# A change to a kernel

A Trainium2 kernel in raw Bass for eight cores. Each change is traced through the code before it is run; then its result is given, and at the end why.

## The inputs

The reference program's inputs, by name, type and shape, before any split over the cores:

~~~text
r_num_features: float32 [2048, 13]
r_cat_features: int32 [2048, 26]
L0_rec_W_num: float32 [13, 64]
L0_rec_b_num: float32 [13, 64]
L0_rec_cat_tables: float32 [26, 1250, 64]
L0_rec_W_Q: float32 [3, 64, 64]
L0_rec_W_K: float32 [3, 64, 64]
L0_rec_W_V: float32 [3, 64, 64]
L0_rec_W_O: float32 [3, 64, 64]
L0_rec_W_Res: float32 [3, 64, 64]
L0_rec_W_final: float32 [1, 2496]
L0_rec_b_final: float32 [1]
~~~

## The kernel

This version passes the check below. Parts that the changes do not touch are left out, as marked.

~~~python
from contextlib import ExitStack
import concourse.bass as bass
from concourse import mybir
F32 = mybir.dt.float32
F32R = mybir.dt.float32r
I32 = mybir.dt.int32
U32 = mybir.dt.uint32
ALU = mybir.AluOpType
ACT = mybir.ActivationFunctionType
AX = mybir.AxisListType.X
B, NUM_NUM, NUM_CAT, VOCAB = 2048, 13, 26, 1250
E, L, H = 64, 3, 2
F = NUM_NUM + NUM_CAT
D = E // H
SCALE = float(D) ** -0.5
P = 128
CORES = 8
PER_CORE = B // CORES
J = 3
T = 2
G = 2
TOK = J * F
QROWS = T * F
GROUP = T * J
GROUPS = -(-PER_CORE // GROUP)
CHUNKS = -(-GROUPS // G)
PAIRS = CHUNKS // 2
COLS = CHUNKS * G * T
MAIN = 17
SAMPLES = G * J
MAIN_ROWS = MAIN * SAMPLES
REST_ROWS = (NUM_CAT - MAIN) * SAMPLES
REST_ODD = P // 2
REST_ALL = REST_ODD + REST_ROWS
CAT_COLS = MAIN_ROWS + REST_ROWS
NUM_ROWS = NUM_NUM * SAMPLES
MAIN_IDX, REST_IDX = CHUNKS * T, PAIRS * T
PARTS = -(-GROUPS * J // P)
ROWS = -(-GROUPS * J // PARTS)
AHEAD, PAST = 3, 4
STEPS = range(-AHEAD, CHUNKS + PAST)
def groups_in(c):
    return min(G, GROUPS - c * G)
def recsys_attention(nc, num, cat, tables, w_key, w_val, wres_t, w_fin, b_fin, out):
    with ExitStack() as ctx:
        def sb(name, shape, dt=F32):
            return ctx.enter_context(nc.sbuf_tensor(name, shape, dt))
        def bank(name):
            return ctx.enter_context(nc.psum_tensor(name, [P, 512], F32))
        def sem(name):
            return ctx.enter_context(nc.semaphore(name))
        def each_layer(name, layers=L):
            return [sem(f"{name}{n}") for n in range(layers)]
# ... lines 54 to 67 left out
        res_parts = [sb(f"res_{part}", [P, L - 1, T, E], F32R) for part in ("hi", "lo")]
        out_parts = [sb(f"out_{part}", [P, H, T, F], F32R) for part in ("hi", "lo")]
        fin_b = sb("fin_b", [ROWS, 1])
        ident = sb("ident", [P, P])
        same = sb("same", [P, J])
        halves = sb("halves", [P, T])
        idx = MAIN_IDX + REST_IDX
        cat_sb = sb("cat_sb", [P, idx + 2], I32)
        cat_all = sb("cat_all", [P, idx + 2])
        cat_f, main_base, rest_base = cat_all[:, 0:idx], cat_all[:, idx:idx + 1], cat_all[:, idx + 1:]
        neg_f = sb("neg_f", [P, idx])
        row_main = sb("row_main", [P, CHUNKS, T], U32)
        row_rest = sb("row_rest", [P, PAIRS, T], U32)
        num_in = sb("num_in", [NUM_ROWS, CHUNKS * T + 2 * E])
        num_sb, num_w, num_b = num_in[:, 0:CHUNKS * T], num_in[:, CHUNKS * T:CHUNKS * T + E], num_in[:, CHUNKS * T + E:]
        tok_main = sb("tok_main", [MAIN_ROWS, CHUNKS, T, E])
        tok_rest = sb("tok_rest", [REST_ALL, PAIRS, T, E])
        tok_num = sb("tok_num", [NUM_ROWS, 2, T, E])
        tok_mul = sb("tok_mul", [NUM_ROWS, T, E])
        x_hi = [sb(f"x_hi{n}", [P, G, TOK], F32R) for n in range(L)]
        x_lo = [sb(f"x_lo{n}", [P, G, TOK], F32R) for n in range(L)]
        x_diag = [sb(f"x_diag{n}", [P, G, J, T, F]) for n in range(L)]
        x_end = sb("x_end", [P, G, J, F])
        keys = [sb(f"keys{n}", [P, G, J, H, F]) for n in range(L)]
        vals = [sb(f"vals{n}", [TOK, G, T, H, E]) for n in range(L - 1)]
        probs = [sb(f"probs{n}", [QROWS, G, H, J, F]) for n in range(L)]
        top = [sb(f"top{n}", [QROWS, G, J, H]) for n in range(L)]
        den = [sb(f"den{n}", [QROWS, G, H, J]) for n in range(L)]
        inv = [sb(f"inv{n}", [QROWS, G, H, J]) for n in range(L)]
        mix = [sb(f"mix{n}", [TOK, G * H, J, T, F]) for n in range(L - 1)]
        worth = sb("worth", [QROWS, H, G, J, F])
        gain = sb("gain", [QROWS, H, G, J, F])
        skip = sb("skip", [P, G, J, F])
        num_h = sb("num_h", [QROWS, H, G, J])
        part_h = sb("part_h", [QROWS, H, G, J])
        partial = sb("partial", [QROWS, CHUNKS * G, J])
        partial_skip = sb("partial_skip", [P, CHUNKS * G, J])
        z, size, ez, y = [sb(name, [ROWS, PARTS * T]) for name in ("z", "size", "ez", "y")]
        ps_key, ps_s, ps_t = bank("ps_key"), bank("ps_s"), bank("ps_t")
        ps_val, ps_worth = bank("ps_val"), bank("ps_worth")
        ps_y = [bank(f"ps_y{n}") for n in range(L - 1)]
        ps_x = bank("ps_x")
        kq_loaded = sem("kq_loaded")
        vo_loaded = sem("vo_loaded")
        res_loaded = sem("res_loaded")
        num_loaded = sem("num_loaded")
        fin_loaded = sem("fin_loaded")
        cat_loaded = sem("cat_loaded")
        res_zeroed = sem("res_zeroed")
        blank = sem("blank")
        masks_made = sem("masks_made")
        key_prod = sem("key_prod")
        val_prod = sem("val_prod")
        out_prod = sem("out_prod")
# ... lines 122 to 126 left out
        parts_made = sem("parts_made")
        idx_step = sem("idx_step")
        mul_done = sem("mul_done")
        num_ready = sem("num_ready")
        main_in = [sem(f"main_in{k}") for k in range(4)]
        rest_in = [sem(f"rest_in{k}") for k in range(2)]
        x_turned = sem("x_turned")
# ... lines 134 to 158 left out
        y_step = sem("y_step")
        written = sem("written")
        tab_rows = tables.rearrange("c v e -> (c v) e")
        mix_t = ps_t[0:TOK, :].rearrange("p (n q) -> p n q", q=P)
        last_l = L - 1
        KEYS_MADE, VALS_MADE, RES_MADE, OUT_MADE = 1, 2, 3, 4
        def chunks_at(i):
            return [i - lag if 0 <= i - lag < CHUNKS else None for lag in range(-AHEAD, PAST + 1)]
        def even(ng):
            return ng * TOK + ng * TOK % 2
        with nc.Block() as block:
            @block.sync
            def _(sp):
                sp.dma_start(cat_sb[:], cat).then_inc(cat_loaded, 16)
                sp.dma_start(val_in[:], w_val).then_inc(vo_loaded, 16)
                sp.dma_start(fin_in[:], w_fin).then_inc(fin_loaded, 16)
                sp.wait_ge(res_zeroed, 1)
                for t in range(T):
                    sp.dma_start(res_w[E * t:E * (t + 1), :, t, :], wres_t.rearrange("l i o -> i l o")).then_inc(res_loaded, 16)
                sp.wait_ge(y_step, 6)
                sp.dma_start(out, y[:]).then_inc(written, 16)
                sp.wait_ge(written, 16)
            @block.gpsimd
            def _(pool):
                def gather_main(c, t):
                    if c >= 4:
                        pool.wait_ge(x_turned, c - 3)
                    pool.indirect_dma_start(
                        out=tok_main[:, c, t, :], out_offset=None, in_=tab_rows,
                        in_offset=bass.IndirectOffsetOnAxis(ap=row_main[0:MAIN_ROWS, c, t:t + 1], axis=0),
                    ).then_inc(main_in[c % 4], 16)
                def gather_rest(m, t):
                    if m >= 2:
                        pool.wait_ge(x_turned, 2 * m - 3)
                    pool.indirect_dma_start(
                        out=tok_rest[:, m, t, :], out_offset=None, in_=tab_rows,
                        in_offset=bass.IndirectOffsetOnAxis(ap=row_rest[0:REST_ALL, m, t:t + 1], axis=0),
                    ).then_inc(rest_in[m % 2], 16)
                def gather_next(i, k):
                    m, odd = (i + 3) // 2, (i + 3) % 2
                    if 1 <= m < PAIRS:
                        if odd == 0:
                            if k < 2:
                                gather_main(2 * m, k)
                            else:
                                gather_rest(m, 0)
                        elif k == 0:
                            gather_rest(m, 1)
                        else:
                            gather_main(2 * m + 1, k - 1)
                def multiply_numbers(c):
                    if c:
                        pool.wait_ge(num_ready, c)
                    nc.gpsimd.tensor_tensor(
                        tok_mul[:], num_w.unsqueeze(1).to_broadcast([NUM_ROWS, T, E]),
                        num_sb[:, c * T:(c + 1) * T].unsqueeze(2).to_broadcast([NUM_ROWS, T, E]),
                        ALU.mult).then_inc(mul_done, 1)
                def add_bias(c):
                    pool.wait_ge(mul_done, c + 1)
                    if c >= 2:
                        pool.wait_ge(x_turned, c - 1)
                    nc.gpsimd.tensor_tensor(tok_num[:, c % 2], tok_mul[:],
                                            num_b.unsqueeze(1).to_broadcast([NUM_ROWS, T, E]), ALU.add).then_inc(num_ready, 1)
                def multiply_skip(c):
                    pool.wait_ge(diag_ready[last_l], c + 1)
                    if c:
                        pool.wait_ge(skip_summed, c)
                    ng = groups_in(c)
                    nc.gpsimd.tensor_tensor(skip[:, 0:ng].rearrange("p g j f -> p (g j) f"),
                                            x_end[:, 0:ng].rearrange("p g j f -> p (g j) f"),
                                            skip_w[:].unsqueeze(1).to_broadcast([P, ng * J, F]), ALU.mult).then_inc(skip_ready, 1)
                def multiply_worth(c):
                    pool.wait_ge(val_ready[last_l], c + 1)
                    pool.wait_ge(exp_ready[last_l], c + 1)
                    if c:
                        pool.wait_ge(num_done, c)
                    ng = groups_in(c)
                    nc.gpsimd.tensor_tensor(gain[:, :, 0:ng].rearrange("p h g j k -> p h g (j k)"),
                                            probs[last_l][:, 0:ng].rearrange("p g h j k -> p h g (j k)"),
                                            worth[:, :, 0:ng].rearrange("p h g j k -> p h g (j k)"), ALU.mult).then_inc(gain_ready, 1)
                nc.gpsimd.memset(res_w[:], 0.0).then_inc(res_zeroed, 1)
                nc.gpsimd.memset(ident[:], 0.0)
                nc.gpsimd.memset(same[:], 1.0).then_inc(blank, 1)
                pool.wait_ge(blank, 1)
                nc.gpsimd.affine_select(out=ident[:], in_=ident[:], compare_op=ALU.not_equal, fill=1.0, base=0,
                                        pattern=[[-1, P]], channel_multiplier=1)
                nc.gpsimd.affine_select(out=same[:], in_=same[:], compare_op=ALU.is_ge, fill=0.0, base=0,
                                        pattern=[[-F, J]], channel_multiplier=1).then_inc(blank, 1)
                pool.wait_ge(blank, 2)
                nc.gpsimd.affine_select(out=same[:], in_=same[:], compare_op=ALU.is_ge, fill=0.0, base=F - 1,
                                        pattern=[[F, J]], channel_multiplier=-1)
                for x in x_diag:
                    last = nc.gpsimd.memset(x[:], 0.0)
                last.then_inc(masks_made, 1)
                pool.wait_ge(idx_step, 5)
                for t in range(T):
                    gather_main(0, t)
                pool.wait_ge(idx_step, 6)
                for t in range(T):
                    gather_rest(0, t)
                pool.wait_ge(num_loaded, 16)
                multiply_numbers(0)
                add_bias(0)
                for t in range(T):
                    gather_main(1, t)
                for i in STEPS:
# ... lines 265 to 272 left out
                    if this is not None:
                        pool.wait_ge(sub_ready[0], this + 1)
                    gather_next(i, 2)
                    if past2 is not None:
                        multiply_worth(past2)
                for k in range(4):
                    pool.wait_ge(main_in[k], 16 * T * len(range(k, CHUNKS, 4)))
                for k in range(2):
                    pool.wait_ge(rest_in[k], 16 * T * len(range(k, PAIRS, 2)))
            @block.tensor
            def _(pe):
                def turn(c):
                    m, rest = c // 2, slice(c % 2 * REST_ODD, c % 2 * REST_ODD + REST_ROWS)
                    pe.wait_ge(main_in[c % 4], 16 * T * (c // 4 + 1))
                    pe.wait_ge(rest_in[m % 2], 16 * T * (m // 2 + 1))
                    pe.wait_ge(num_ready, c + 1)
                    if c:
                        pe.wait_ge(diag_ready[0], c)
                    nc.tensor.transpose(ps_x[:, 0:MAIN_ROWS], tok_main[:, c].rearrange("p t e -> p (t e)"),
                                        ident[0:MAIN_ROWS, 0:MAIN_ROWS])
                    nc.tensor.transpose(ps_x[:, MAIN_ROWS:CAT_COLS], tok_rest[rest, m].rearrange("p t e -> p (t e)"),
                                        ident[rest, rest])
                    nc.tensor.transpose(ps_x[:, CAT_COLS:CAT_COLS + NUM_ROWS], tok_num[:, c % 2].rearrange("p t e -> p (t e)"),
                                        ident[0:NUM_ROWS, 0:NUM_ROWS]).then_inc(x_turned, 1)
                def by_parts(out, w_parts, x_parts, stop=True):
                    for k, (w, x) in enumerate(((0, 0), (0, 1), (1, 0))):
                        last = nc.tensor.matmul(out, w_parts[w], x_parts[x], start=(k == 0), stop=(stop and k == 2), skip_group_check=True)
                    return last
                def flat(parts, *at):
                    names = "abcd"[:len(parts[0].shape) - 1 - len(at)]
                    return [x[(slice(None), *at)].rearrange(f"p {' '.join(names)} -> p ({' '.join(names)})") for x in parts]
                def x_parts(n, ng):
                    return [x[:].rearrange("p g x -> p (g x)")[:, 0:even(ng)] for x in (x_hi[n], x_lo[n])]
                def project_keys(n, c):
                    ng = groups_in(c)
                    high, low = x_parts(n, ng)
                    pe.wait_ge(hi_ready[n], c + 1)
# ... lines 310 to 318 left out
                def project_values(n, c):
                    for g in range(groups_in(c)):
                        last = by_parts(ps_val[0:TOK, g * T * H * E:(g + 1) * T * H * E], (x_hi[n][:, g, :], x_lo[n][:, g, :]),
                                        flat(val_parts, n))
                    last.then_inc(val_done[n], 1)
                def project_worth(c):
                    ng = groups_in(c)
                    for h in range(H):
                        last = by_parts(ps_worth[0:QROWS, h * G * TOK:h * G * TOK + even(ng)], flat(out_parts, h), x_parts(last_l, ng))
                    last.then_inc(val_done[last_l], 1)
                def turn_probs(n, c):
                    for g in range(groups_in(c)):
                        for h in range(H):
                            k = (g * H + h) * P
                            last = nc.tensor.transpose(ps_t[0:TOK, k:k + QROWS], probs[n][:, g, h, :, :].rearrange("p j k -> p (j k)"),
                                                       ident[0:QROWS, 0:QROWS])
                    last.then_inc(t_done[n], 1)
                def score(n, c):
                    for g in range(groups_in(c)):
                        for j in range(J):
                            k = (g * J + j) * H * F
                            last = nc.tensor.matmul(ps_s[0:QROWS, k:k + H * F], x_diag[n][:, g, j, :, :].rearrange("p t q -> p (t q)"),
                                                    keys[n][:, g, j, :, :].rearrange("p h k -> p (h k)"),
                                                    start=True, stop=True, skip_group_check=True)
                    last.then_inc(s_done[n], 1)
                def skip_into(n, c):
                    ng = groups_in(c)
                    by_parts(ps_y[n][:, 0:even(ng)], flat(res_parts, n), x_parts(n, ng), stop=False)
                def mix_values(n, c):
                    for g in range(groups_in(c)):
                        for h in range(H):
                            for t in range(T):
                                last = nc.tensor.matmul(ps_y[n][E * t:E * (t + 1), g * TOK:(g + 1) * TOK], vals[n][:, g, t, h, :],
                                                        mix[n][:, g * H + h, :, t, :],
                                                        start=False, stop=(h == H - 1), skip_group_check=True)
                    last.then_inc(y_done[n], 1)
                def wait(s, count):
                    if count > 0:
                        pe.wait_ge(s, count)
# ... lines 358 to 365 left out
                for h, ps in enumerate((ps_val, ps_worth)):
# ... lines 367 to 370 left out
                    nc.tensor.matmul(ps[0:E, (L - 1) * E:L * E], wo_sb[rows, L - 1, :], wv_sb[rows, L - 1, 0, :],
                                     start=True, stop=True, skip_group_check=True).then_inc(val_prod, 1)
                pe.wait_ge(masks_made, 1)
                turn(0)
# ... lines 375 to 379 left out
                nc.tensor.matmul(ps_s[:, H * F:(H + 1) * F], wres_sb, fin_w,
                                 start=True, stop=True, skip_group_check=True).then_inc(out_prod, 1)
                keys_taken = values_taken = turned_taken = (None, 0)
                scores_taken = (out_kept, 1)
                for i in STEPS:
# ... lines 385 to 451 left out
                    if this is not None:
                        pe.wait_ge(val_ready[0], this + 1)
                        pe.wait_ge(mix_ready[0], this + 1)
                        mix_values(0, this)
                pe.wait_ge(fin_done, CHUNKS)
                pe.wait_ge(diag_ready[0], CHUNKS)
                for part in range(PARTS):
                    rows = slice(part * ROWS, (part + 1) * ROWS)
                    for x, ones in ((partial, same[0:QROWS, 0:T]), (partial_skip, halves[:])):
                        last = nc.tensor.matmul(ps_x[0:ROWS, part * T:(part + 1) * T], x[:].rearrange("p s j -> p (s j)")[:, rows], ones,
                                                start=(x is partial), stop=(x is partial_skip), skip_group_check=True)
                last.then_inc(z_done, 1)
            @block.scalar
            def _(act):
                def copy(to, of):
                    return nc.scalar.activation(to, of, ACT.Copy)
                def tokens(ng, rows):
                    return ps_x[rows, 0:G * TOK].rearrange("p (f g j) -> p g j f", g=G, j=J)[:, 0:ng]
                def sums(n, ng, rows):
                    return ps_y[n - 1][rows, 0:ng * TOK].rearrange("p (g j f) -> p g j f", g=ng, j=J)
                def take_high(n, ng, x):
                    copy(x_hi[n][:, 0:ng].rearrange("p g (j f) -> p g j f", j=J), x).then_inc(hi_ready[n], 1)
                def take_halves(n, ng, xs):
                    for t, x in enumerate(xs):
                        last = copy(x_diag[n][E * t:E * (t + 1), 0:ng, :, t, :], x)
                    last.then_inc(diag_ready[n], 1)
                half_rows = [slice(E * t, E * (t + 1)) for t in range(T)]
                def take_x_high(c):
                    ng = groups_in(c)
                    act.wait_ge(x_turned, c + 1)
                    take_high(0, ng, tokens(ng, slice(0, P)))
                def take_x_halves(c):
                    ng = groups_in(c)
                    act.wait_ge(lo_ready[0], c + 1)
                    take_halves(0, ng, [tokens(ng, rows) for rows in half_rows])
                def take_y_high(n, c):
                    ng = groups_in(c)
                    act.wait_ge(y_done[n], c + 1)
                    take_high(n + 1, ng, sums(n + 1, ng, slice(0, P)))
                def take_y_halves(n, c):
                    ng = groups_in(c)
                    act.wait_ge(lo_ready[n + 1], c + 1)
                    if n + 1 == last_l:
                        if c:
                            act.wait_ge(skip_ready, c)
                        copy(x_end[:, 0:ng], sums(n + 1, ng, slice(0, P)))
                    take_halves(n + 1, ng, [sums(n + 1, ng, rows) for rows in half_rows])
                def take_keys(n, c):
                    ng = groups_in(c)
                    act.wait_ge(key_done[n], c + 1)
                    copy(keys[n][:, 0:ng].rearrange("p g j h k -> p h (g j) k"),
                         ps_key[:, 0:H * G * TOK].rearrange("p (h n k) -> p h n k", h=H, k=F)[:, :, 0:ng * J]).then_inc(key_ready[n], 1)
                def take_values(n, c):
                    ng = groups_in(c)
                    act.wait_ge(val_done[n], c + 1)
                    copy(vals[n][:, 0:ng].rearrange("p g t h e -> p (g t h e)"), ps_val[0:TOK, 0:ng * T * H * E]).then_inc(val_ready[n], 1)
                def take_worth(c):
                    ng = groups_in(c)
                    act.wait_ge(val_done[last_l], c + 1)
                    if c:
                        act.wait_ge(gain_ready, c)
                    copy(worth[:, :, 0:ng].rearrange("p h g j k -> p h (g j k)"),
                         ps_worth[0:QROWS, 0:H * G * TOK].rearrange("p (h x) -> p h x", h=H)[:, :, 0:ng * TOK]).then_inc(val_ready[last_l], 1)
                def spread(n, c, js=range(J)):
                    k = groups_in(c) * H
                    act.wait_ge(t_done[n], c + 1)
                    for j in js:
                        last = nc.scalar.activation(mix[n][:, 0:k, j, :, :].rearrange("p n t q -> p n (t q)"), mix_t[:, 0:k, 0:QROWS],
                                                    ACT.Copy, scale=same[0:TOK, j:j + 1])
                    if j == J - 1:
                        last.then_inc(mix_ready[n], 1)
                def exponentials(n, c):
                    ng = groups_in(c)
                    act.wait_ge(sub_ready[n], c + 1)
                    nc.scalar.activation(probs[n][:, 0:ng], probs[n][:, 0:ng], ACT.Exp, scale=SCALE).then_inc(exp_ready[n], 1)
                act.dma_start(key_in[:], w_key).then_inc(kq_loaded, 16)
                act.dma_start(num_in[:], num).then_inc(num_loaded, 16)
                act.dma_start(fin_b[:], b_fin).then_inc(fin_loaded, 16)
                act.wait_ge(key_kept, H)
# ... lines 531 to 581 left out
            def _(dve):
                def sums(n, c):
                    ng = groups_in(c)
                    dve.wait_ge(exp_ready[n], c + 1)
                    nc.vector.tensor_reduce(den[n][:, 0:ng], probs[n][:, 0:ng], AX, ALU.add).then_inc(den_ready[n], 1)
                def invert(n, c):
                    ng = groups_in(c)
                    dve.wait_ge(den_ready[n], c + 1)
                    nc.vector.reciprocal(inv[n][:, 0:ng], den[n][:, 0:ng]).then_inc(inv_ready[n], 1)
                def probabilities(n, c):
                    k = groups_in(c) * H * J
                    dve.wait_ge(inv_ready[n], c + 1)
                    whole = probs[n][:].rearrange("p g h j k -> p (g h j) k")[:, 0:k]
                    nc.vector.tensor_tensor(whole, whole,
                                            inv[n][:].rearrange("p g h j -> p (g h j)")[:, 0:k].unsqueeze(2).to_broadcast([QROWS, k, F]),
                                            ALU.mult).then_inc(p_ready[n], 1)
                def maxima(n, c):
                    dve.wait_ge(s_done[n], c + 1)
                    for g in range(groups_in(c)):
                        nc.vector.tensor_reduce(top[n][:, g].rearrange("p j h -> p (j h)"),
                                                ps_s[0:QROWS, g * J * H * F:(g + 1) * J * H * F].rearrange("p (r k) -> p r k", k=F),
                                                AX, ALU.max).then_inc(top_ready[n], 1)
                def subtract(n, c):
                    for g in range(groups_in(c)):
                        dve.wait_ge(top_ready[n], c * G + (g + 1))
                        last = nc.vector.tensor_tensor(
                            probs[n][:, g].rearrange("p h j k -> p j h k"),
                            ps_s[0:QROWS, g * J * H * F:(g + 1) * J * H * F].rearrange("p (j h k) -> p j h k", j=J, h=H),
                            top[n][:, g].unsqueeze(3).to_broadcast([QROWS, J, H, F]), ALU.subtract)
                    last.then_inc(sub_ready[n], 1)
                def low_part(n, c):
                    ng = groups_in(c)
                    dve.wait_ge(hi_ready[n], c + 1)
                    if n:
                        whole = ps_y[n - 1][:, 0:ng * TOK].rearrange("p (g j f) -> p g j f", g=ng, j=J)
                    else:
                        whole = ps_x[:, 0:G * TOK].rearrange("p (f g j) -> p g j f", g=G, j=J)[:, 0:ng]
                    nc.vector.tensor_tensor(x_lo[n][:, 0:ng].rearrange("p g (j f) -> p g j f", j=J), whole,
                                            x_hi[n][:, 0:ng].rearrange("p g (j f) -> p g j f", j=J), ALU.subtract).then_inc(lo_ready[n], 1)
                def skip_logits(c):
                    ng = groups_in(c)
                    dve.wait_ge(skip_ready, c + 1)
                    nc.vector.tensor_reduce(partial_skip[:, c * G:c * G + ng, :].rearrange("p g j -> p (g j)"),
                                            skip[:, 0:ng].rearrange("p g j f -> p (g j) f"), AX, ALU.add).then_inc(skip_summed, 1)
                def head_logits(c):
                    ng = groups_in(c)
                    dve.wait_ge(gain_ready, c + 1)
                    nc.vector.tensor_reduce(num_h[:, :, 0:ng], gain[:, :, 0:ng], AX, ALU.add).then_inc(num_done, 1)
                def head_means(c):
                    ng = groups_in(c)
                    dve.wait_ge(inv_ready[last_l], c + 1)
                    dve.wait_ge(num_done, c + 1)
                    nc.vector.tensor_tensor(part_h[:, :, 0:ng], num_h[:, :, 0:ng], inv[last_l][:, 0:ng].rearrange("p g h j -> p h g j"),
                                            ALU.mult).then_inc(part_done, 1)
                def add_heads(c):
                    ng = groups_in(c)
                    dve.wait_ge(part_done, c + 1)
                    nc.vector.tensor_tensor(partial[:, c * G:c * G + ng, :], part_h[:, 0, 0:ng], part_h[:, 1, 0:ng],
                                            ALU.add).then_inc(fin_done, 1)
                for x in (key_w, val_w, out_w, halves):
                    nc.vector.memset(x[:], 0.0)
                dve.wait_ge(cat_loaded, 16)
                nc.vector.tensor_copy(cat_all[:], cat_sb[:]).then_inc(idx_step, 1)
                dve.wait_ge(idx_step, 1)
                nc.vector.tensor_scalar(neg_f[:], cat_f, 0.0, float(VOCAB), ALU.is_lt, ALU.mult).then_inc(idx_step, 1)
                dve.wait_ge(idx_step, 2)
                nc.vector.tensor_tensor(neg_f[:], cat_f, neg_f[:], ALU.add).then_inc(idx_step, 1)
                dve.wait_ge(idx_step, 3)
                nc.vector.tensor_scalar(cat_f, neg_f[:], 0.0, float(VOCAB - 1), ALU.max, ALU.min).then_inc(idx_step, 1)
                dve.wait_ge(idx_step, 4)
                nc.vector.tensor_scalar(row_main[:].rearrange("p c t -> p (c t)"), cat_f[:, 0:MAIN_IDX], main_base, None,
                                        ALU.add).then_inc(idx_step, 1)
                nc.vector.tensor_scalar(row_rest[:].rearrange("p m t -> p (m t)"), cat_f[:, MAIN_IDX:], rest_base, None,
                                        ALU.add).then_inc(idx_step, 1)
                for x in (partial, partial_skip):
                    nc.vector.memset(x[:, GROUPS:, :], 0.0)
                for t in range(T):
                    nc.vector.memset(halves[E * t:E * (t + 1), t:t + 1], 1.0)
                for h, ps in enumerate((ps_key, ps_t)):
                    dve.wait_ge(key_prod, h + 1)
                    for t in range(T):
                        half = slice(E * t, E * (t + 1))
                        last = nc.vector.tensor_copy(key_w[half, :, h, t, :], ps[half, 0:L * E].rearrange("p (n x) -> p n x", n=L))
                    last.then_inc(key_kept, 1)
                for h, ps in enumerate((ps_val, ps_worth)):
                    dve.wait_ge(val_prod, h + 1)
                    for t in range(T):
                        half = slice(E * t, E * (t + 1))
                        last = nc.vector.tensor_copy(val_w[half, :, t, h, :], ps[half, 0:(L - 1) * E].rearrange("p (n x) -> p n x", n=L - 1))
                    last.then_inc(val_kept, 1)
                for h, ps in enumerate((ps_val, ps_worth)):
                    last = nc.vector.tensor_copy(mixed_w[:, h, :, :], ps[0:E, (L - 1) * E:L * E].unsqueeze(1).to_broadcast([E, T, E]))
                last.then_inc(mixed_kept, 1)
                def low_weights(k, whole, parts):
                    dve.wait_ge(hi_made, k)
                    nc.vector.tensor_tensor(parts[1][:], whole[:], parts[0][:], ALU.subtract).then_inc(parts_made, 1)
                low_weights(KEYS_MADE, key_w, key_parts)
                low_part(0, 0)
                low_weights(VALS_MADE, val_w, val_parts)
                dve.wait_ge(out_prod, 1)
                for t in range(T):
                    half = slice(E * t, E * (t + 1))
# ... lines 684 to 687 left out
                for i in STEPS:
# ... lines 689 to 722 left out
                    if ahead1:
                        low_part(0, ahead1)
                dve.wait_ge(fin_loaded, 16 * 2)
                dve.wait_ge(z_done, 1)
                nc.vector.tensor_scalar(z[:], ps_x[0:ROWS, 0:PARTS * T], fin_b[:, 0:1], None, ALU.add).then_inc(y_step, 1)
                dve.wait_ge(y_step, 1)
                nc.vector.scalar_tensor_tensor(out=size[:], in0=z[:], scalar=-1.0, in1=z[:], op0=ALU.mult, op1=ALU.max).then_inc(y_step, 1)
                dve.wait_ge(e_done, 1)
                nc.vector.tensor_scalar(y[:], ez[:], 1.0, None, ALU.add).then_inc(y_step, 1)
                nc.vector.scalar_tensor_tensor(out=z[:], in0=z[:], scalar=0.0, in1=ez[:], op0=ALU.is_ge,
                                               op1=ALU.max).then_inc(y_step, 1)
                dve.wait_ge(y_step, 3)
                nc.vector.reciprocal(size[:], y[:]).then_inc(y_step, 1)
                dve.wait_ge(y_step, 5)
                nc.vector.tensor_tensor(y[:], z[:], size[:], ALU.mult).then_inc(y_step, 1)
def kernel(**inputs):
    import numpy as np
    import concourse.bacc as bacc
    from concourse.bass_utils import run_bass_kernel_spmd as run
    a = {k.removeprefix("L0_rec_"): np.asarray(v) for k, v in inputs.items()}
    order = np.minimum(np.arange(COLS * J), PER_CORE - 1)
    def by_category(x):
        rows = x[order].reshape(CHUNKS, G, T, J, NUM_CAT).transpose(4, 1, 3, 0, 2).reshape(CAT_COLS, CHUNKS, T)
        main, rest = np.zeros((P, CHUNKS, T), np.int32), np.zeros((P, PAIRS, T), np.int32)
        main[:MAIN_ROWS] = rows[:MAIN_ROWS]
        rest[:REST_ROWS] = rows[MAIN_ROWS:, 0::2]
        rest[REST_ODD:REST_ALL] = rows[MAIN_ROWS:, 1::2]
        return np.concatenate([main.reshape(P, -1), rest.reshape(P, -1)], axis=1)
    def by_number(x):
        return np.ascontiguousarray(x[order].reshape(CHUNKS, G, T, J, NUM_NUM).transpose(4, 1, 3, 0, 2).reshape(NUM_ROWS, CHUNKS * T))
    fin = a["W_final"].reshape(F, E)
    shared = {
        "tables": a["cat_tables"],
        "w_key": np.stack([a["W_K"]] * T + [a["W_Q"]]).transpose(2, 1, 0, 3),
        "w_val": np.stack([a["W_V"]] * T + [a["W_O"].transpose(0, 2, 1)]).transpose(2, 1, 0, 3),
        "wres_t": a["W_Res"][:L - 1].transpose(0, 2, 1),
        "w_fin": np.concatenate([fin[NUM_NUM:].T, fin[:NUM_NUM].T] + [a["W_Res"][L - 1]] * T, axis=1),
        "b_fin": np.repeat(a["b_final"][None], ROWS, axis=0),
    }
    shared = {k: np.ascontiguousarray(v) for k, v in shared.items()}
    first_row = np.repeat(np.arange(NUM_CAT, dtype=np.int32) * VOCAB, SAMPLES)
    base = np.zeros((P, 2), np.int32)
    base[:MAIN_ROWS, 0] = first_row[:MAIN_ROWS]
    base[:REST_ROWS, 1] = base[REST_ODD:REST_ALL, 1] = first_row[MAIN_ROWS:]
    num_weights = np.concatenate([np.repeat(a[name], SAMPLES, axis=0) for name in ("W_num", "b_num")], axis=1)
    cores = []
    for c in range(CORES):
        mine = slice(c * PER_CORE, (c + 1) * PER_CORE)
        cores.append({"num": np.concatenate([by_number(a["r_num_features"][mine]), num_weights], axis=1),
                      "cat": np.concatenate([by_category(a["r_cat_features"][mine]), base], axis=1)} | shared)
    nc = bacc.Bacc("TRN2", target_bir_lowering=False, num_devices=CORES)
    args = [nc.dram_tensor(f"in_{name}", x.shape, mybir.dt.from_np(x.dtype), kind="ExternalInput").ap() for name, x in cores[0].items()]
    args.append(nc.dram_tensor("out_y", (ROWS, PARTS * T), F32, kind="ExternalOutput").ap())
    recsys_attention(nc, *args)
    r = run(nc, [{f"in_{k}": v for k, v in x.items()} for x in cores], core_ids=list(range(CORES)))
    def in_order(y):
        rows = np.asarray(y).reshape(ROWS, PARTS, T).transpose(1, 0, 2).reshape(-1, T)[:GROUPS * J]
        return rows.reshape(GROUPS, J, T).transpose(0, 2, 1).reshape(-1)[:PER_CORE]
    return np.ascontiguousarray(np.concatenate([in_order(x["out_y"]) for x in r.results]))
~~~

## The check

Each version is built for the chip and then run in the instruction-level simulator with its race detector on. The run must end, and the outputs must be finite and agree with the reference within bounds. A version can fail by a data race, a semaphore race, a deadlock, NaN or inf, wrong values, a read of memory that it has not written, or a refusal by the build. The simulator fills memory that was never written with NaN and refuses most reads of bytes that still belong to an earlier tile.

## Change 1, to the kernel above

~~~diff
--- before.py
+++ after.py
@@ -24,17 +24,17 @@
 GROUP = T * J
 GROUPS = -(-PER_CORE // GROUP)
 CHUNKS = -(-GROUPS // G)
-PAIRS = CHUNKS // 2
-COLS = CHUNKS * G * T
+NT = G * T
+COLS = CHUNKS * NT
+CAT_ROWS = J * NUM_CAT
+NUM_ROWS = J * NUM_NUM
 MAIN = 17
-SAMPLES = G * J
-MAIN_ROWS = MAIN * SAMPLES
-REST_ROWS = (NUM_CAT - MAIN) * SAMPLES
+MAIN_GROUP = MAIN * J
+REST_GROUP = CAT_ROWS - MAIN_GROUP
+MAIN_ROWS, REST_ROWS = G * MAIN_GROUP, G * REST_GROUP
 REST_ODD = P // 2
 REST_ALL = REST_ODD + REST_ROWS
-CAT_COLS = MAIN_ROWS + REST_ROWS
-NUM_ROWS = NUM_NUM * SAMPLES
-MAIN_IDX, REST_IDX = CHUNKS * T, PAIRS * T
+PAIRS = CHUNKS // 2
 PARTS = -(-GROUPS * J // P)
 ROWS = -(-GROUPS * J // PARTS)
 AHEAD, PAST = 3, 4
@@ -71,19 +71,17 @@
         ident = sb("ident", [P, P])
         same = sb("same", [P, J])
         halves = sb("halves", [P, T])
-        idx = MAIN_IDX + REST_IDX
-        cat_sb = sb("cat_sb", [P, idx + 2], I32)
-        cat_all = sb("cat_all", [P, idx + 2])
-        cat_f, main_base, rest_base = cat_all[:, 0:idx], cat_all[:, idx:idx + 1], cat_all[:, idx + 1:]
-        neg_f = sb("neg_f", [P, idx])
+        main_sb, rest_sb = [sb(name, [P, COLS], I32) for name in ("main_sb", "rest_sb")]
+        main_f, rest_f, neg_f = [sb(name, [P, COLS]) for name in ("main_f", "rest_f", "neg_f")]
+        base_sb, base_f = sb("base_sb", [P, 2], I32), sb("base_f", [P, 2])
         row_main = sb("row_main", [P, CHUNKS, T], U32)
         row_rest = sb("row_rest", [P, PAIRS, T], U32)
-        num_in = sb("num_in", [NUM_ROWS, CHUNKS * T + 2 * E])
+        num_in = sb("num_in", [G * NUM_ROWS, CHUNKS * T + 2 * E])
         num_sb, num_w, num_b = num_in[:, 0:CHUNKS * T], num_in[:, CHUNKS * T:CHUNKS * T + E], num_in[:, CHUNKS * T + E:]
         tok_main = sb("tok_main", [MAIN_ROWS, CHUNKS, T, E])
         tok_rest = sb("tok_rest", [REST_ALL, PAIRS, T, E])
-        tok_num = sb("tok_num", [NUM_ROWS, 2, T, E])
-        tok_mul = sb("tok_mul", [NUM_ROWS, T, E])
+        tok_num = sb("tok_num", [G * NUM_ROWS, 2, T, E])
+        tok_mul = sb("tok_mul", [G * NUM_ROWS, T, E])
         x_hi = [sb(f"x_hi{n}", [P, G, TOK], F32R) for n in range(L)]
         x_lo = [sb(f"x_lo{n}", [P, G, TOK], F32R) for n in range(L)]
         x_diag = [sb(f"x_diag{n}", [P, G, J, T, F]) for n in range(L)]
@@ -112,7 +110,11 @@
         res_loaded = sem("res_loaded")
         num_loaded = sem("num_loaded")
         fin_loaded = sem("fin_loaded")
-        cat_loaded = sem("cat_loaded")
+        main_loaded = sem("main_loaded")
+        rest_loaded = sem("rest_loaded")
+        base_loaded = sem("base_loaded")
+        rest_blank = sem("rest_blank")
+        base_made = sem("base_made")
         res_zeroed = sem("res_zeroed")
         blank = sem("blank")
         masks_made = sem("masks_made")
@@ -162,6 +164,7 @@
         mix_t = ps_t[0:TOK, :].rearrange("p (n q) -> p n q", q=P)
         last_l = L - 1
         KEYS_MADE, VALS_MADE, RES_MADE, OUT_MADE = 1, 2, 3, 4
+        MAIN_IDX_MADE, REST_IDX_MADE = 5, 10
         def chunks_at(i):
             return [i - lag if 0 <= i - lag < CHUNKS else None for lag in range(-AHEAD, PAST + 1)]
         def even(ng):
@@ -169,7 +172,17 @@
         with nc.Block() as block:
             @block.sync
             def _(sp):
-                sp.dma_start(cat_sb[:], cat).then_inc(cat_loaded, 16)
+                for g in range(G):
+                    rows, skip = slice(g * MAIN_GROUP, (g + 1) * MAIN_GROUP), g * T
+                    sp.dma_start(main_sb[rows, 0:COLS - skip], cat[0:MAIN_GROUP, skip:COLS]).then_inc(main_loaded, 16)
+                    sp.dma_start(base_sb[rows, 0:1], cat[0:MAIN_GROUP, COLS:], allow_slow_non_contiguous=True).then_inc(base_loaded, 16)
+                sp.wait_ge(rest_blank, 1)
+                for odd in range(2):
+                    for g in range(G):
+                        first, skip = odd * REST_ODD + g * REST_GROUP, (odd * G + g) * T
+                        rows = slice(first, first + REST_GROUP)
+                        sp.dma_start(rest_sb[rows, 0:COLS - skip], cat[MAIN_GROUP:, skip:COLS]).then_inc(rest_loaded, 16)
+                        sp.dma_start(base_sb[rows, 1:2], cat[MAIN_GROUP:, COLS:], allow_slow_non_contiguous=True).then_inc(base_loaded, 16)
                 sp.dma_start(val_in[:], w_val).then_inc(vo_loaded, 16)
                 sp.dma_start(fin_in[:], w_fin).then_inc(fin_loaded, 16)
                 sp.wait_ge(res_zeroed, 1)
@@ -189,7 +202,7 @@
                     ).then_inc(main_in[c % 4], 16)
                 def gather_rest(m, t):
                     if m >= 2:
-                        pool.wait_ge(x_turned, 2 * m - 3)
+                        pool.wait_ge(x_turned, 2 * m - 2)
                     pool.indirect_dma_start(
                         out=tok_rest[:, m, t, :], out_offset=None, in_=tab_rows,
                         in_offset=bass.IndirectOffsetOnAxis(ap=row_rest[0:REST_ALL, m, t:t + 1], axis=0),
@@ -210,15 +223,15 @@
                     if c:
                         pool.wait_ge(num_ready, c)
                     nc.gpsimd.tensor_tensor(
-                        tok_mul[:], num_w.unsqueeze(1).to_broadcast([NUM_ROWS, T, E]),
-                        num_sb[:, c * T:(c + 1) * T].unsqueeze(2).to_broadcast([NUM_ROWS, T, E]),
+                        tok_mul[:], num_w.unsqueeze(1).to_broadcast([G * NUM_ROWS, T, E]),
+                        num_sb[:, c * T:(c + 1) * T].unsqueeze(2).to_broadcast([G * NUM_ROWS, T, E]),
                         ALU.mult).then_inc(mul_done, 1)
                 def add_bias(c):
                     pool.wait_ge(mul_done, c + 1)
                     if c >= 2:
                         pool.wait_ge(x_turned, c - 1)
                     nc.gpsimd.tensor_tensor(tok_num[:, c % 2], tok_mul[:],
-                                            num_b.unsqueeze(1).to_broadcast([NUM_ROWS, T, E]), ALU.add).then_inc(num_ready, 1)
+                                            num_b.unsqueeze(1).to_broadcast([G * NUM_ROWS, T, E]), ALU.add).then_inc(num_ready, 1)
                 def multiply_skip(c):
                     pool.wait_ge(diag_ready[last_l], c + 1)
                     if c:
@@ -250,10 +263,10 @@
                 for x in x_diag:
                     last = nc.gpsimd.memset(x[:], 0.0)
                 last.then_inc(masks_made, 1)
-                pool.wait_ge(idx_step, 5)
+                pool.wait_ge(idx_step, MAIN_IDX_MADE)
                 for t in range(T):
                     gather_main(0, t)
-                pool.wait_ge(idx_step, 6)
+                pool.wait_ge(idx_step, REST_IDX_MADE)
                 for t in range(T):
                     gather_rest(0, t)
                 pool.wait_ge(num_loaded, 16)
@@ -282,18 +295,21 @@
             @block.tensor
             def _(pe):
                 def turn(c):
+                    ng = groups_in(c)
                     m, rest = c // 2, slice(c % 2 * REST_ODD, c % 2 * REST_ODD + REST_ROWS)
+                    x = ps_x[:, 0:G * TOK].rearrange("p (g x) -> p g x", g=G)
                     pe.wait_ge(main_in[c % 4], 16 * T * (c // 4 + 1))
                     pe.wait_ge(rest_in[m % 2], 16 * T * (m // 2 + 1))
                     pe.wait_ge(num_ready, c + 1)
                     if c:
                         pe.wait_ge(diag_ready[0], c)
-                    nc.tensor.transpose(ps_x[:, 0:MAIN_ROWS], tok_main[:, c].rearrange("p t e -> p (t e)"),
+                    nc.tensor.transpose(x[:, :, 0:MAIN_GROUP], tok_main[:, c].rearrange("p t e -> p (t e)"),
                                         ident[0:MAIN_ROWS, 0:MAIN_ROWS])
-                    nc.tensor.transpose(ps_x[:, MAIN_ROWS:CAT_COLS], tok_rest[rest, m].rearrange("p t e -> p (t e)"),
+                    nc.tensor.transpose(x[:, :, MAIN_GROUP:CAT_ROWS], tok_rest[rest, m].rearrange("p t e -> p (t e)"),
                                         ident[rest, rest])
-                    nc.tensor.transpose(ps_x[:, CAT_COLS:CAT_COLS + NUM_ROWS], tok_num[:, c % 2].rearrange("p t e -> p (t e)"),
-                                        ident[0:NUM_ROWS, 0:NUM_ROWS]).then_inc(x_turned, 1)
+                    rows = ng * NUM_ROWS
+                    nc.tensor.transpose(x[:, 0:ng, CAT_ROWS:TOK],
+                                        tok_num[0:rows, c % 2].rearrange("p t e -> p (t e)"), ident[0:rows, 0:rows]).then_inc(x_turned, 1)
                 def by_parts(out, w_parts, x_parts, stop=True):
                     for k, (w, x) in enumerate(((0, 0), (0, 1), (1, 0))):
                         last = nc.tensor.matmul(out, w_parts[w], x_parts[x], start=(k == 0), stop=(stop and k == 2), skip_group_check=True)
@@ -466,7 +482,7 @@
                 def copy(to, of):
                     return nc.scalar.activation(to, of, ACT.Copy)
                 def tokens(ng, rows):
-                    return ps_x[rows, 0:G * TOK].rearrange("p (f g j) -> p g j f", g=G, j=J)[:, 0:ng]
+                    return ps_x[rows, 0:ng * TOK].rearrange("p (g f j) -> p g j f", g=ng, j=J)
                 def sums(n, ng, rows):
                     return ps_y[n - 1][rows, 0:ng * TOK].rearrange("p (g j f) -> p g j f", g=ng, j=J)
                 def take_high(n, ng, x):
@@ -615,7 +631,7 @@
                     if n:
                         whole = ps_y[n - 1][:, 0:ng * TOK].rearrange("p (g j f) -> p g j f", g=ng, j=J)
                     else:
-                        whole = ps_x[:, 0:G * TOK].rearrange("p (f g j) -> p g j f", g=G, j=J)[:, 0:ng]
+                        whole = ps_x[:, 0:ng * TOK].rearrange("p (g f j) -> p g j f", g=ng, j=J)
                     nc.vector.tensor_tensor(x_lo[n][:, 0:ng].rearrange("p g (j f) -> p g j f", j=J), whole,
                                             x_hi[n][:, 0:ng].rearrange("p g (j f) -> p g j f", j=J), ALU.subtract).then_inc(lo_ready[n], 1)
                 def skip_logits(c):
@@ -638,21 +654,29 @@
                     dve.wait_ge(part_done, c + 1)
                     nc.vector.tensor_tensor(partial[:, c * G:c * G + ng, :], part_h[:, 0, 0:ng], part_h[:, 1, 0:ng],
                                             ALU.add).then_inc(fin_done, 1)
+                nc.vector.memset(base_sb[:], 0)
+                nc.vector.memset(rest_sb[:], 0).then_inc(rest_blank, 1)
                 for x in (key_w, val_w, out_w, halves):
                     nc.vector.memset(x[:], 0.0)
-                dve.wait_ge(cat_loaded, 16)
-                nc.vector.tensor_copy(cat_all[:], cat_sb[:]).then_inc(idx_step, 1)
-                dve.wait_ge(idx_step, 1)
-                nc.vector.tensor_scalar(neg_f[:], cat_f, 0.0, float(VOCAB), ALU.is_lt, ALU.mult).then_inc(idx_step, 1)
-                dve.wait_ge(idx_step, 2)
-                nc.vector.tensor_tensor(neg_f[:], cat_f, neg_f[:], ALU.add).then_inc(idx_step, 1)
-                dve.wait_ge(idx_step, 3)
-                nc.vector.tensor_scalar(cat_f, neg_f[:], 0.0, float(VOCAB - 1), ALU.max, ALU.min).then_inc(idx_step, 1)
-                dve.wait_ge(idx_step, 4)
-                nc.vector.tensor_scalar(row_main[:].rearrange("p c t -> p (c t)"), cat_f[:, 0:MAIN_IDX], main_base, None,
-                                        ALU.add).then_inc(idx_step, 1)
-                nc.vector.tensor_scalar(row_rest[:].rearrange("p m t -> p (m t)"), cat_f[:, MAIN_IDX:], rest_base, None,
-                                        ALU.add).then_inc(idx_step, 1)
+                def make_rows(steps, raw, whole, base, rows, k):
+                    ps = slice(0, base.shape[0])
+                    idx, neg = [x[ps].rearrange("p (n x) -> p n x", x=k)[:, :, 0:T] for x in (whole, neg_f)]
+                    nc.vector.tensor_copy(idx, raw[ps].rearrange("p (n x) -> p n x", x=k)[:, :, 0:T]).then_inc(idx_step, 1)
+                    dve.wait_ge(idx_step, steps + 1)
+                    nc.vector.tensor_scalar(neg, idx, 0.0, float(VOCAB), ALU.is_lt, ALU.mult).then_inc(idx_step, 1)
+                    dve.wait_ge(idx_step, steps + 2)
+                    nc.vector.tensor_tensor(neg, idx, neg, ALU.add).then_inc(idx_step, 1)
+                    dve.wait_ge(idx_step, steps + 3)
+                    nc.vector.tensor_scalar(idx, neg, 0.0, float(VOCAB - 1), ALU.max, ALU.min).then_inc(idx_step, 1)
+                    dve.wait_ge(idx_step, steps + 4)
+                    nc.vector.tensor_scalar(rows[ps], idx, base, None, ALU.add).then_inc(idx_step, 1)
+                dve.wait_ge(base_loaded, 16 * 3 * G)
+                nc.vector.tensor_copy(base_f[:], base_sb[:]).then_inc(base_made, 1)
+                dve.wait_ge(main_loaded, 16 * G)
+                dve.wait_ge(base_made, 1)
+                make_rows(0, main_sb, main_f, base_f[0:MAIN_ROWS, 0:1], row_main, G * T)
+                dve.wait_ge(rest_loaded, 16 * 2 * G)
+                make_rows(MAIN_IDX_MADE, rest_sb, rest_f, base_f[0:REST_ALL, 1:2], row_rest, 2 * G * T)
                 for x in (partial, partial_skip):
                     nc.vector.memset(x[:, GROUPS:, :], 0.0)
                 for t in range(T):
@@ -742,14 +766,9 @@
     a = {k.removeprefix("L0_rec_"): np.asarray(v) for k, v in inputs.items()}
     order = np.minimum(np.arange(COLS * J), PER_CORE - 1)
     def by_category(x):
-        rows = x[order].reshape(CHUNKS, G, T, J, NUM_CAT).transpose(4, 1, 3, 0, 2).reshape(CAT_COLS, CHUNKS, T)
-        main, rest = np.zeros((P, CHUNKS, T), np.int32), np.zeros((P, PAIRS, T), np.int32)
-        main[:MAIN_ROWS] = rows[:MAIN_ROWS]
-        rest[:REST_ROWS] = rows[MAIN_ROWS:, 0::2]
-        rest[REST_ODD:REST_ALL] = rows[MAIN_ROWS:, 1::2]
-        return np.concatenate([main.reshape(P, -1), rest.reshape(P, -1)], axis=1)
+        return np.ascontiguousarray(x[order].reshape(COLS, J, NUM_CAT).transpose(2, 1, 0).reshape(CAT_ROWS, COLS))
     def by_number(x):
-        return np.ascontiguousarray(x[order].reshape(CHUNKS, G, T, J, NUM_NUM).transpose(4, 1, 3, 0, 2).reshape(NUM_ROWS, CHUNKS * T))
+        return np.ascontiguousarray(x[order].reshape(CHUNKS, G, T, J, NUM_NUM).transpose(1, 4, 3, 0, 2).reshape(G * NUM_ROWS, CHUNKS * T))
     fin = a["W_final"].reshape(F, E)
     shared = {
         "tables": a["cat_tables"],
@@ -760,11 +779,9 @@
         "b_fin": np.repeat(a["b_final"][None], ROWS, axis=0),
     }
     shared = {k: np.ascontiguousarray(v) for k, v in shared.items()}
-    first_row = np.repeat(np.arange(NUM_CAT, dtype=np.int32) * VOCAB, SAMPLES)
-    base = np.zeros((P, 2), np.int32)
-    base[:MAIN_ROWS, 0] = first_row[:MAIN_ROWS]
-    base[:REST_ROWS, 1] = base[REST_ODD:REST_ALL, 1] = first_row[MAIN_ROWS:]
-    num_weights = np.concatenate([np.repeat(a[name], SAMPLES, axis=0) for name in ("W_num", "b_num")], axis=1)
+    base = np.repeat(np.arange(NUM_CAT, dtype=np.int32) * VOCAB, J)[:, None]
+    num_weights = np.concatenate([np.repeat(a[name], J, axis=0) for name in ("W_num", "b_num")], axis=1)
+    num_weights = np.concatenate([num_weights] * G)
     cores = []
     for c in range(CORES):
         mine = slice(c * PER_CORE, (c + 1) * PER_CORE)
~~~

### Trace

1. The hunks, in the diff's order.
   - Constants: NT=4, COLS=88, CAT_ROWS=78, NUM_ROWS=39, MAIN_GROUP=51, REST_GROUP=27, MAIN_ROWS=102, REST_ROWS=54, REST_ALL=118; CHUNKS=22, GROUPS=43, PAIRS=11.
   - Buffers: main_sb, rest_sb, main_f, rest_f, neg_f [128,88]; base_sb, base_f [128,2]; num_in, tok_num, tok_mul on 78 partitions.
   - Semaphores: cat_loaded goes; main_loaded, rest_loaded, base_loaded, rest_blank, base_made come. idx_step marks are 5 and 10.
   - SP: one load becomes twelve (main, base column 0, rest, base column 1).
   - Pool: gather_rest wait 2m-3 becomes 2m-2; number shapes; idx_step waits.
   - PE: turn writes ps_x grouped by g.
   - ACT and DVE: ps_x views; DVE memsets of base_sb and rest_sb; make_rows.
   - Host: by_category, by_number, base, num_weights.

2. Host shapes. by_category gives [78,88], and the base column [78,1] makes cat [78,89]. Row f*3+j and column 4c+2g+t name sample 3*col+j, the same sample order as before. num is [78,44] beside weights [78,128], total 172 = 44+128. These shapes agree with the slices used.

3. main_sb. For g=0, rows 0:51 receive columns 0:88; for g=1, rows 51:102 receive cat columns 2:88 into 0:86. Are columns 86 and 87 of rows 51:102, never written, read? make_rows views x=4 and takes `[:, :, 0:T]`, so the last columns are 84 and 85. Chunk 0 reads columns 0,1; chunk 10 reads 40,41; chunk 21 reads 84,85, which for g=1 hold cat 86,87. No unwritten byte is read, and the values match.

4. rest_sb. `first` is 0, 27, 64, 91 with skips 0, 2, 4, 6. For pair m the view reads 8m+t, meaning cat 8m+4odd+2g+t, that is chunk 2m+odd. The last is 80,81, giving at most cat 87. Rows 54 to 63 come only from the memset. SP's `wait_ge(rest_blank, 1)` stands before the rest loads, and the memset of rest_sb carries the increment, so that pair is ordered.

5. base_sb. The question is whether its memset is ordered with all six loads into it. DVE's first instruction is `nc.vector.memset(base_sb[:], 0)`, which covers both columns of all 128 partitions. It has no increment; the following rest_sb memset has rest_blank. VectorE is a strict FIFO according to the Trainium skill (PSUM page), and the rest loads of column 1 at least come behind rest_blank.
   The main loads of column 0 are different. In SP's first loop, `base_sb[rows, 0:1]` for rows 0:51 and 51:102 is started before `sp.wait_ge(rest_blank, 1)`. Nothing precedes that loop on SP: the printed block begins with it. So two DMA writes to column 0 of rows 0:102 and the memset write to the same bytes have no semaphore between them in either direction. DVE does not wait for base_loaded until after the memset, and SP does not wait for DVE until after issuing these loads.
   A later wait cannot order them. `base_loaded` reaching 96 comes from six loads and is awaited after the memset is issued, which is no edge from memset to DMA. This is a write-write race on every schedule, whichever lands last. In practice a load takes about 2 µs, so the memset likely lands first and the values come out right, but the order is by timing alone.

6. Counts on the remaining waits. base_loaded: 2+4 loads, 96 = 16*3*2. main_loaded: 32. rest_loaded: 64 = 16*2*2. DVE's memsets precede its wait for base_loaded, so SP's wait on rest_blank is always met; no cycle appears. idx_step runs 1 to 5 for main and 6 to 10 for rest, each dependent pair having a wait. neg_f is overwritten in the second call only after step 4 of the first was awaited through the chain at steps 6 and later. base_f is guarded by base_made.

7. gather_rest. For t=0 it runs at i=2m-3 in `gather_next(i, 2)`, after `pool.wait_ge(sub_ready[0], this + 1)`. Chunk i subtracted means chunk i was turned, so x_turned is at least 2m-2 already. The t=1 call comes one step later. The stricter count therefore cannot stall, at m=2 (i=1) or m=10 (i=17).

8. turn. The first output is x[:, 0:2, 0:51], 102 columns for 102 input partitions; the second is [51:78], 54 columns from rows 0:54 or 64:118; the third is 78 columns, or 39 when ng=1 at c=21. Partition g*51+f*3+j goes to g*117+f*3+j, and the readers' `(g f j)` view reads exactly that. For ng=1 they read 0:117, all written. The elements are fp32, so the pairing rule for narrow transposes does not apply, and 234 columns stay in one bank. Overwriting is guarded by `diag_ready[0]` as printed. The DVE and ACT operand shapes are equal to their outputs.

9. Pool's number multiply runs over 78 partitions with num_w, num_sb and tok_mul all [78,...], after `num_loaded`. tok_num's two slots stay guarded by x_turned c-1. The left-out parts of the steps are not needed for these findings. Whether the builder accepts `allow_slow_non_contiguous` is not shown, and it is no ground for a verdict.

10. Weighing. The index layout, counts and PSUM views hold. One fault stands on printed lines alone: the memset of base_sb against SP's two column-0 loads, unordered on every schedule and at the very start of the run. The race detector should report it before any later stage. The forecast is a data race.

Verdict before the run: it fails with a data race (chance of passing: 5 in 100).

### Result

The version failed with a data race.

~~~text
RaceCondition: Single-core race (core 0)
WRITE(base_sb) without proper synchronization with prior op WRITE(base_sb) which is DVE instruction #1, but this WRITE is only synchronized with DVE instructions through #0. The current op is SDMA packets on HWDGE queue of SP (qSPDynamicHW) engines 0,1,2 (#1 on engine 0).
Prior Instruction I-4402 : DVE Memset out=[dt.int32@base_sb_set:[[2, 128], [1, 2]]] mode=Const constant=0 
Current Instruction I-53 :  SP DMACopy out=[dt.int32@base_sb_set:[[2, 51], [1, 1]]] in=[dt.int32@in_cat_set+88:[[89, 51], [1, 1]]] queue=qSPDynamicHW mode=Copy oob_is_err=True cce_op=AluOpType.bypass single_packet=False ant_dge_precooked=True  update:S[base_loaded]+=16
~~~

## Trying a fix

Step 5 found this fault. DVE #1 is the `base_sb` memset; SP's I-53 is the g=0 load: 51 rows of column 0, source offset 88. The rows 51:102 load shares it. Both need `rest_blank`, already carried by the next memset; `main_sb` has no memset.

~~~diff
--- before.py
+++ after.py
@@ -173,9 +173,9 @@
             @block.sync
             def _(sp):
+                sp.wait_ge(rest_blank, 1)
                 for g in range(G):
                     rows, skip = slice(g * MAIN_GROUP, (g + 1) * MAIN_GROUP), g * T
                     sp.dma_start(main_sb[rows, 0:COLS - skip], cat[0:MAIN_GROUP, skip:COLS]).then_inc(main_loaded, 16)
                     sp.dma_start(base_sb[rows, 0:1], cat[0:MAIN_GROUP, COLS:], allow_slow_non_contiguous=True).then_inc(base_loaded, 16)
-                sp.wait_ge(rest_blank, 1)
                 for odd in range(2):
                     for g in range(G):
~~~

Placed before SP's first loop, the wait puts all six `base_sb` loads behind both memsets, because `rest_blank` rises with the later memset on DVE's in-order queue. It adds no cycle: both memsets precede every DVE wait. The totals 96, 32 and 64 stay. The remaining risk is a fault hidden by so early a stop, in the stepped transposes into `ps_x` or the new index layout; the recount of both found none. Chance of passing: 90 in 100.

The patched version failed with a data race.

~~~text
PsumBankConflict: PSUM bank conflict (core 0): PE WRITE(ps_x) and the earlier PE WRITE(ps_x) both use PSUM bank 7, partitions 0-31, and nothing orders them: the earlier instruction is PE instruction #1718 and engine PE is only synchronized with PE instructions through #1681. PSUM collision: two Tensor Engine matmuls from different row tiles (stationary operands at SBUF partitions 64 and 0, tiling mode 64x128) write the same PSUM bank quadrant (partitions 0-127 and 0-127) without ordering. The PE array runs different row tiles of one tiling mode concurrently; on trn2 this is NRT error 1004 (PSUM_COLLISION) at 4 or more fp32 columns per matmul and silently wrong sums at 1-2 columns. Order the two with a semaphore wait, or put them on different banks. (neuron-cc's scheduler fences such pairs, in a pass concourse does not run; Tile serializes the accesses to each PSUM bank.)
[cut]
~~~

### A second try, on top of the first

The first fault is gone; another, hidden by it, now shows. The message, cut at its end, reports two PE writes to `ps_x` in bank 7, from row tiles at partitions 64 and 0 in mode 64x128, the earlier being #1718. In `turn`, an odd chunk transposes 54 rows of `tok_rest` from partition 64. Change 1 then gives the third transpose `rows = ng * NUM_ROWS`. Chunk 21 is odd and has ng=1, so that is 39 rows from partition 0, which fit a 64-row tile. The base used 78 rows, and every full chunk still does, needing all 128 rows. The first transpose has 102. A repair can keep the third in the 128-row mode. `multiply_numbers` and `add_bias` fill all 78 partitions, so no new wait is needed; no other printed transpose in `turn` takes its row count from ng.

~~~diff
--- before.py
+++ after.py
@@ -296,5 +296,4 @@
             def _(pe):
                 def turn(c):
-                    ng = groups_in(c)
                     m, rest = c // 2, slice(c % 2 * REST_ODD, c % 2 * REST_ODD + REST_ROWS)
                     x = ps_x[:, 0:G * TOK].rearrange("p (g x) -> p g x", g=G)
@@ -308,6 +307,6 @@
                     nc.tensor.transpose(x[:, :, MAIN_GROUP:CAT_ROWS], tok_rest[rest, m].rearrange("p t e -> p (t e)"),
                                         ident[rest, rest])
-                    rows = ng * NUM_ROWS
-                    nc.tensor.transpose(x[:, 0:ng, CAT_ROWS:TOK],
+                    rows = G * NUM_ROWS
+                    nc.tensor.transpose(x[:, :, CAT_ROWS:TOK],
                                         tok_num[0:rows, c % 2].rearrange("p t e -> p (t e)"), ident[0:rows, 0:rows]).then_inc(x_turned, 1)
                 def by_parts(out, w_parts, x_parts, stop=True):
~~~

With `rows` at 78 in every chunk, the third transpose of chunk 21 has the shape that full chunks already ran with, so no second 64-row tile meets the one at partition 64. The 39 extra columns end at 234 of `ps_x`, inside the bank; readers with ng=1 stop at 117. Host padding makes the second group's numbers finite. What remains is the final stage and the comparison of values, which neither run reached; the recounted layout agrees. Chance of passing: 93 in 100.

The patched version passed the check.

The pass confirms both repairs together; neither was tested alone in a passing run, and the patched version was not run on a chip. Both faults are cured, but the wait above SP's first loop orders more than needed: the two `main_sb` loads lose their overlap with the memsets. With both `main_sb` loads issued first, it could stand between them and the column-0 loads. The last chunk's number transpose gives up its trim to `ng`. Another place for that repair is a semaphore wait between the two transposes.

## Why change 1 failed

The first rule comes from the overview pages of the Trainium skill: engines run independently and only semaphores order them. The earlier passing kernel loaded the bases as part of `cat_sb` with one DMA and no memset, so it had no second writer. On a chip, a memset landing after the two column-0 loads would zero the bases of the 17 main categories, and those after the first would gather from the first table; column 1 is loaded behind `rest_blank`. The load's roughly 2 µs makes that order unlikely, but nothing forbids it (not run).

The second rule is on the PSUM page of the Trainium skill: queue order does not keep apart two TensorE writes from different row tiles of one tiling mode into one bank and quadrant. Before the change the transposes on either side of the one from partition 64 had 102 and 78 rows in every chunk, too many for a 64-row tile.

The trace in hindsight. Step 5 decided the first fault, and it holds. The recounted numbers hold: six base loads give 96, `main_loaded` reaches 32, `rest_loaded` 64, and the last main columns read are 84 and 85. Step 7 rested partly on left-out lines, since it takes `this` to be chunk i. Step 9 left open whether the builder accepts `allow_slow_non_contiguous`; the first message shows such a load built, and the patched version keeps that argument.

Step 8 had the facts of the second fault in hand, the rows 64:118 of the odd chunks and the 39 columns at c=21, but checked only columns, the bank and the readers, not the row tiles. Step 10 therefore weighed a single fault. The patched version keeps the `gather_rest` wait and the grouped `ps_x` views, and its pass supports steps 7 and 8 on these, apart from the trimmed last transpose.

To carry over. When a change adds a memset under buffers that DMAs on another queue fill, check for each load, column by column, that a wait on an increment that covers the memset stands before its issue. A wait placed later in the same queue protects only the loads after it. When a change trims the rows of a transpose for a short last chunk, check whether it now fits a smaller row tile beside a neighbour that writes the same PSUM bank from another start partition.
